# A change to a kernel

A Trainium2 kernel in Tile. Each change is traced through the code before it is run; then its result is given, and at the end why.

## The inputs

From the reference program:

~~~python
kernel_name = 'mk_gnn_preln_d1_gnn_r8_719f78'
~~~

The reference program's inputs, by name, type and shape:

~~~text
x: float32 [12500, 128]
src: int32 [212500]
dst: int32 [212500]
edge_attr_128: float32 [212500, 128]
edge_weight1: float32 [212500, 1]
L0_gnn_Wq: float32 [128, 128]
L0_gnn_bq: float32 [128]
L0_gnn_Wk: float32 [128, 128]
L0_gnn_bk: float32 [128]
L0_gnn_Wv: float32 [128, 128]
L0_gnn_bv: float32 [128]
L0_gnn_Wo: float32 [128, 128]
L0_gnn_bo: float32 [128]
L0_gnn_lam: float32 []
~~~

## The kernel

This version passes the check below. Parts that the changes do not touch are left out, as marked.

~~~python
from contextlib import ExitStack
import concourse.bass as bass
import concourse.tile as tile
from concourse import mybir
# ... lines 5 to 10 stand in the diff
AX = mybir.AxisListType
PSUM = bass.MemoryType.PSUM
DRAM = bass.MemoryType.DRAM
P = 128
HEADS = 8
DIM = 16
SCALE = 0.25
EPS = 1e-5
# ... lines 19 to 21 left out
def tile_sorted_path(ctx: ExitStack, tc: tile.TileContext, flag, x, src, dst, edge_attr, edge_weight,
                     Wq, bq, Wk, bk, Wv, bv, Wo, bo, lam, out):
    nc = tc.nc
    N, F = x.shape
    E = src.shape[0]
    NS = 4
    W = 512
    NJ = W // P
    NC = -(-E // (NS * W))
    Q = NC * W
    RS = Q // P
    NR = NS * RS
    NG = NR // P
    STEP = 3132
    OFF = 49
    MUL, SH = 482, 4
    PAD = 1000000
    assert NR == NG * P and NS * Q - E < Q
    def base(c):
        return (MUL * c) >> SH
    NLOC = base(NC - 1) + P
    NB = -(-N // P)
    NREST = N - (NB - 1) * P
    NQB = -(-NLOC // P)
    NROWS = STEP * (NS - 1) + NQB * P
    EDGE = 32
    FLAG = 1000.0
    OVER = NLOC - STEP
    LEAD = STEP - base(NC - 1)
    FEND = STEP - LEAD
    NFIN = -(-(FEND - OFF) // P)
    FIN0 = FEND - NFIN * P
    TAIL = N - (STEP * (NS - 1) - OFF + FEND)
    assert OVER == 2 * OFF and 0 <= FIN0 <= OFF and LEAD + OVER == P and 0 < TAIL <= P
    consts = ctx.enter_context(tc.tile_pool(name="f_consts", bufs=1))
# ... lines 57 to 63 stand in the diff
    jp = consts.tile([P, P], I32, name="f_jp")
    nc.gpsimd.iota(jp, pattern=[[1, P]], base=0, channel_multiplier=-1)
    ident = consts.tile([P, P], F32, name="f_ident")
    nc.vector.tensor_scalar(ident, jp, 0.0, None, op0=ALU.is_equal)
    col_i = consts.tile([P, P], I32, name="col_i")
    nc.gpsimd.iota(col_i, pattern=[[1, P]], base=0, channel_multiplier=0)
    cols = consts.tile([P, P], F32, name="cols")
    nc.vector.tensor_copy(cols, col_i)
    marked = consts.tile([P, P], F32, name="marked")
    nc.vector.tensor_scalar(marked, cols, FLAG, None, op0=ALU.add)
    row_i = consts.tile([P, 1], I32, name="row_i")
    nc.gpsimd.iota(row_i, pattern=[[0, 1]], base=0, channel_multiplier=1)
    row = consts.tile([P, 1], F32, name="row")
    nc.vector.tensor_copy(row, row_i)
    row_pre = consts.tile([P, 1], F32, name="row_pre")
    nc.vector.tensor_scalar(row_pre, row, float(STEP - base(NC - 1)), None, op0=ALU.add)
    eps = consts.tile([P, 1], F32, name="f_eps")
    nc.vector.memset(eps, EPS)
    ones = consts.tile([P, 1], F32, name="f_ones")
    nc.vector.memset(ones, 1.0)
    gather = consts.tile([P, 3, 32], F32, name="gather")
    spread = consts.tile([P, NS, F], F32, name="spread")
    wT = consts.tile([P, 4, F], F32, name="wT")
    bk_c = consts.tile([P, 1], F32, name="bk_c")
    bv_c = consts.tile([P, 1], F32, name="bv_c")
    bq_c = consts.tile([P, 1], F32, name="bq_c")
    bq_r = consts.tile([P, F], F32, name="bq_r")
    bo_r = consts.tile([P, F], F32, name="bo_r")
    spot = consts.tile([P, NR], I32, name="spot")
    last = consts.tile([P, NC, NS, NJ], F32, name="last")
    table = consts.tile([P, 2, EDGE + NQB * P], F32, name="table")
    edge = ctx.enter_context(tc.tile_pool(name="f_edge", bufs=8))
    GF = E // (P * P)
    RF = E // P - GF * P
    assert GF == NG - 1
    def natural(t, to, shift=0, eng=nc.sync):
        eng.dma_start(to[:, :GF, :],
                      t[shift:shift + GF * P * P].rearrange("(g q p) -> q g p", q=P, p=P))
        e0 = GF * P * P + shift
        eng.dma_start(to[:RF, GF, :], t[e0:e0 + RF * P].rearrange("(q p) -> q p", p=P))
        e0 += RF * P
        eng.dma_start(to[RF:RF + 1, GF, :E - e0], t[None, e0:E])
    with ExitStack() as head:
        small = head.enter_context(tc.tile_pool(name="f_small", bufs=1))
        prep = head.enter_context(tc.tile_pool(name="f_prep", bufs=1))
        node = head.enter_context(tc.tile_pool(name="f_node", bufs=2))
        keep_x = head.enter_context(tc.tile_pool(name="f_keep_x", bufs=1))
        lam_sb = small.tile([1, 1], F32, name="f_lam")
        nc.sync.dma_start(lam_sb, lam[None, :])
        wq_in = small.tile([P, F], F32, name="wq_in")
        nc.scalar.dma_start(wq_in, Wq)
        G = 8
        xs = keep_x.tile([P, NB, F], F32, name="xs")
        nc.gpsimd.memset(xs[:, NB - 1, :], 0.0)
        s_i = prep.tile([P, NG, P], I32, name="s_i")
        nc.gpsimd.memset(s_i[:, GF, :], 0)
        for b0 in range(0, NB, G):
# ... lines 121 to 125 left out
        fill = small.tile([1, NR * P - E], F32, name="fill")
# ... lines 127 to 130 left out
        other = small.tile([1, 1], I32, name="other")
        nc.vector.tensor_scalar(other, lam_sb, 1.0, None, op0=ALU.not_equal)
        power = nc.values_load(other[0:1, 0:1])
        with tc.If(power > 0) as is_one:
            JE = E // P
            lam_all = small.tile([P, 1], F32, name="lam_all")
            nc.sync.dma_start(lam_all, lam[None, :].to_broadcast([P, 1]))
            wt = prep.tile([P, JE + 1], F32, name="mark")
# ... lines 139 to 150 left out
        def turn_weight(i, w_in):
            w_ps = prep_ps.tile([P, 4, P], F32, name="f_t_ps")
            nc.tensor.transpose(w_ps[:, 0, :], w_in, ident)
            nc.scalar.copy(wT[:, i, :], w_ps[:, 0, :])
        def turned(t, r0, nr):
            t_ps = prep_ps.tile([P, 4, P], F32, name="f_t_ps")
            for g in range(nr):
                nc.tensor.transpose(t_ps[:, g, :], t[:, r0 + g, :], ident)
            return t_ps.rearrange("p g q -> p (g q)")
        with tc.manual_schedule():
            turn_weight(0, wq_in)
            r_i = small.tile([P, NG], I32, name="r_i")
            nc.gpsimd.iota(r_i, pattern=[[P, NG]], base=0, channel_multiplier=1)
# ... lines 164 to 166 left out
            d_i = prep.tile([P, NG, P], I32, name="d_i")
            n_i = prep.tile([P, NG, P], I32, name="n_i")
# ... lines 169 to 171 left out
            r_f = small.tile([P, NG], F32, name="r_f")
            nc.vector.tensor_copy(r_f, r_i)
            st = small.tile([P, NG], F32, name="st")
            nc.vector.tensor_scalar(st, r_f, float(RS), None, op0=ALU.is_ge)
            for s in range(2, NS):
                m = small.tile([P, NG], F32, name="f_m")
                nc.vector.tensor_scalar(m, r_f, float(s * RS), None, op0=ALU.is_ge)
                nc.vector.tensor_add(st, st, m)
            win = small.tile([P, NG], F32, name="win")
            nc.vector.scalar_tensor_tensor(win, st, float(-RS), r_f, op0=ALU.mult, op1=ALU.add)
            w_i = small.tile([P, NG], I32, name="w_i")
            nc.vector.tensor_copy(w_i, win)
            w_j = small.tile([P, NG], I32, name="w_j")
            nc.vector.tensor_single_scalar(w_j, w_i, 2, op=ALU.logical_shift_right)
            nc.vector.tensor_scalar(win, w_j, float(MUL), None, op0=ALU.mult)
            nc.vector.tensor_copy(w_i, win)
            nc.vector.tensor_single_scalar(w_j, w_i, SH, op=ALU.logical_shift_right)
            nc.vector.tensor_scalar(win, w_j, float(-OFF), None, op0=ALU.add)
            nc.vector.scalar_tensor_tensor(win, st, float(STEP), win, op0=ALU.mult, op1=ALU.add)
            H = 4
            NH = -(-NB // H)
# ... lines 193 to 199 left out
            for i in range(NH + 3):
                if i < NH:
# ... lines 202 to 210 left out
                    nc.scalar.activation(inv[i][:, :nb], mean[i][:, :nb, 1:2], AF.Sqrt, bias=eps)
                if 1 <= i <= NH:
                    k = i - 1
                    hs[k] = node.tile([P, H, F], F32, name="f_h", bufs=3)
                    for b in range(min(H, NB - k * H)):
# ... lines 216 to 219 left out
                        else:
                            eng = nc.gpsimd if b == 3 or b == 2 and k % 2 else nc.vector
                            eng.tensor_scalar(h, xb, mean[k][:, b, 0:1], inv[k][:, b, :],
                                              op0=ALU.subtract, op1=ALU.mult)
                if i < NH:
                    nc.vector.reciprocal(inv[i][:, :nb], inv[i][:, :nb])
                    nc.vector.scalar_tensor_tensor(off[i][:, :nb], mean[i][:, :nb, 0:1], -1.0,
                                                   inv[i][:, :nb], op0=ALU.mult, op1=ALU.mult)
                if 2 <= i <= NH + 1:
# ... lines 229 to 231 left out
                    for b in range(nk):
                        nc.tensor.transpose(h_ps[k][:, b, :], hs[k][:, b, :], ident)
                    nc.scalar.activation(xs[:, k * H:k * H + nk, :], h_ps[k][:, :nk], AF.Relu)
                if 3 <= i:
# ... lines 236 to 243 left out
                    nc.scalar.copy(qg[:, k % 2 * H:k % 2 * H + nk], q_ps[k][:, :nk])
# ... lines 245 to 257 left out
                if i == 4:
                    w_in = small.tile([P, 3, F], F32, name="f_w_in")
# ... lines 260 to 272 left out
                if i == 8:
                    nc.vector.tensor_scalar(s_f, s_i, float(OFF), None, op0=ALU.add)
                if i >= 10 and i % 2 == 0 and (i - 10) * 2 < NG:
                    g0 = (i - 10) * 2
                    ng = min(4, NG - g0)
                    nc.scalar.copy(spot[:, g0 * P:(g0 + ng) * P], turned(s_f, g0, ng)[:, :ng * P])
            loc = prep.tile([P, NG, P], F32, name="s_i")
            nc.vector.tensor_tensor(loc, d_i, win[:, :, None].to_broadcast([P, NG, P]),
                                    op=ALU.subtract)
            loc_b = prep.tile([P, NG, P], BF, name="loc_b")
            nc.scalar.copy(loc_b, loc)
            nc.sync.dma_start(dl_tab.rearrange("(g q) p -> q g p", q=P), loc_b)
            gap = prep.tile([P, NG, P], F32, name="s_f")
            nc.vector.tensor_tensor(gap, n_i, d_i, op=ALU.subtract)
            end = prep.tile([P, NG, P], F32, name="d_i")
            nc.vector.tensor_scalar(end, gap, 0.0, None, op0=ALU.not_equal)
            far = prep.tile([P, NG, P], F32, name="n_i")
            nc.scalar.mul(far, end, -FAR)
            nc.sync.dma_start(far_tab.rearrange("(g q) p -> q g p", q=P), far)
            while h_sent < NB:
                send_h(nc.sync)
            mark = prep.tile([P, NG, P], F32, name="mark")
            nc.vector.scalar_tensor_tensor(mark, end, FLAG, loc, op0=ALU.mult, op1=ALU.add)
            for g0 in range(0, NG, 4):
                ng = min(4, NG - g0)
                m_ps = turned(mark, g0, ng)
                r = g0 * P
                while r < (g0 + ng) * P:
                    s = r // RS
                    r2 = min((s + 1) * RS, (g0 + ng) * P)
                    nc.scalar.copy(
                        last[:, (r - s * RS) // NJ:(r2 - s * RS) // NJ, s, :],
                        m_ps[:, r - g0 * P:r2 - g0 * P].rearrange("p (c j) -> p c j", j=NJ))
                    r = r2
            t_i = small.tile([P, 1], I32, name="t_i")
            t_f = small.tile([P, 1], F32, name="t_f")
            nc.vector.tensor_single_scalar(t_i, row_i, 4, op=ALU.logical_shift_right)
            nc.vector.tensor_copy(t_f, t_i)
            for i in range(3):
                d = small.tile([P, 32], F32, name="d")
                nc.vector.tensor_scalar(d, cols[:, :32], t_f, float(-8 * i), op0=ALU.subtract,
                                        op1=ALU.add)
                nc.vector.tensor_scalar(gather[:, i, :], d, 0.0, None, op0=ALU.is_equal)
            u_i = small.tile([P, 1], I32, name="u_i")
            u_f = small.tile([P, 1], F32, name="u_f")
            nc.vector.tensor_single_scalar(u_i, row_i, 7, op=ALU.bitwise_and)
            nc.vector.tensor_copy(u_f, u_i)
            c_i = small.tile([P, P], I32, name="c_i")
            c_f = small.tile([P, P], F32, name="c_f")
            nc.vector.tensor_single_scalar(c_i, col_i, 4, op=ALU.logical_shift_right)
            nc.vector.tensor_copy(c_f, c_i)
            same = small.tile([P, P], F32, name="same")
            nc.vector.tensor_scalar(same, c_f, u_f, None, op0=ALU.is_equal)
            for s in range(NS):
                m = small.tile([P, 1], F32, name="m")
                m2 = small.tile([P, 1], F32, name="m2")
                nc.vector.tensor_scalar(m, row, float(32 * s), None, op0=ALU.is_ge)
                nc.vector.tensor_scalar(m2, row, float(32 * s + 24), None, op0=ALU.is_lt)
                nc.vector.tensor_mul(m, m, m2)
                nc.vector.tensor_scalar(spread[:, s, :], same, m, None, op0=ALU.mult)
            worst = small.tile([P, 1], F32, name="worst")
            nc.vector.tensor_reduce(worst, gap.rearrange("q g p -> q (g p)"), AX.X, ALU.min)
            nc.vector.tensor_scalar(worst, worst, 0.0, None, op0=ALU.is_lt)
            outer = small.tile([P, NG, 3], F32, name="outer")
            for i, t in enumerate((0, P - 1, (E - 1) % P)):
                nc.vector.tensor_copy(outer[:, :, i], loc[:, :, t])
            bad = small.tile([P, NG, 3], F32, name="bad")
            nc.vector.tensor_scalar(bad, outer, float(P - 1), None, op0=ALU.is_gt)
            nc.vector.scalar_tensor_tensor(bad, outer, PAD / 2.0, bad, op0=ALU.is_lt, op1=ALU.mult)
            nc.vector.scalar_tensor_tensor(bad, outer, 0.0, bad, op0=ALU.is_lt, op1=ALU.add)
            most = small.tile([P, 1], F32, name="most")
            nc.vector.tensor_reduce(most, bad.rearrange("q g i -> q (g i)"), AX.X, ALU.max)
            nc.vector.tensor_add(worst, worst, most)
            cut = small.tile([NS - 1, 2], I32, name="f_cut")
# ... lines 347 to 349 left out
            long = small.tile([NS - 1, 1], F32, name="long")
            nc.vector.tensor_tensor(long, cut[:, 0:1], cut[:, 1:2], op=ALU.is_equal)
            nc.vector.tensor_add(worst[:NS - 1, :], worst[:NS - 1, :], long)
            sum_ps = prep_ps.tile([P, 4, P], F32, name="f_t_ps")
            nc.tensor.matmul(sum_ps[:1, 0, :1], worst, ones, start=True, stop=True)
            nc.vector.tensor_copy(flag, sum_ps[:1, 0, :1])
    work = ctx.enter_context(tc.tile_pool(name="f_work", bufs=2))
    late = ctx.enter_context(tc.tile_pool(name="f_late", bufs=2))
    ps = ctx.enter_context(tc.tile_pool(name="f_ps", bufs=2, space=PSUM))
    ps1 = ctx.enter_context(tc.tile_pool(name="f_ps1", bufs=1, space=PSUM))
    later = []
    def tab_at(i, c0, n):
# ... lines 362 to 380 stand in the diff
        nc.vector.tensor_mul(r[:, :n], r[:, :n], tab_at(1, c0, n))
    def nodes_out(parts, queues=(nc.sync,)):
        hT = late.tile([P, NS, P], F32, name="hTb")
        xb = late.tile([P, NS, F], F32, name="xb")
        v = late.tile([P, NS, P], F32, name="v")
        y = late.tile([P, NS, F], F32, name="y", bufs=1)
        nb = NS
        def load():
            for b, (n0, (lo, hi), _, _) in enumerate(parts):
                if hi - lo < P:
                    nc.gpsimd.memset(hT[:, b, :], 0.0)
                    nc.gpsimd.memset(xb[:, b, :], 0.0)
                nc.sync.dma_start(hT[:, b, lo:hi], hT_tab[:, n0 + lo:n0 + hi])
                nc.sync.dma_start(xb[lo:hi, b, :], x[n0 + lo:n0 + hi, :])
        def values():
            v_ps = ps1.tile([P, NS, P], F32, name="fin")
            nc.tensor.matmul(v_ps[:, :nb, :], wT[:, 2, :], hT[:, :nb, :], start=True, stop=True)
            return lambda: nc.scalar.activation(v[:, :nb, :], v_ps[:, :nb, :], AF.Identity, bias=bv_c)
        def weigh():
            s_ps = ps1.tile([P, NS, P], F32, name="fin")
            for b, (_, _, _, rs) in enumerate(parts):
# ... lines 402 to 410 left out
        def finish(o_ps):
            nc.vector.tensor_add(y[:, :nb, :], o_ps[:, :nb, :],
                                 bo_r[:, None, :].to_broadcast([P, nb, F]))
            nc.vector.scalar_tensor_tensor(y[:, :nb, :], y[:, :nb, :], SLOPE, y[:, :nb, :],
                                           op0=ALU.mult, op1=ALU.max)
            nc.vector.tensor_add(y[:, :nb, :], y[:, :nb, :], xb[:, :nb, :])
            for b, (n0, _, (lo, hi), _) in enumerate(parts):
                queues[b % len(queues)].dma_start(out[n0 + lo:n0 + hi, :], y[lo:hi, b, :])
        return [load, values, weigh, project]
    class Step:
        def __init__(self, c, j0, n, chunk=None):
            self.c, self.j0, self.n = c, j0, n
            self.chunk = chunk
            self.w = n * P
            self.b0 = base(max(c, 0))
# ... lines 426 to 439 stand in the diff
                r0 = self.e0[s] // P
                for j in range(self.n):
                    nc.gpsimd.indirect_dma_start(
                        out=self.qs[s][:, self.j0 + j, :], out_offset=None, in_=q_tab[:, :],
                        in_offset=bass.IndirectOffsetOnAxis(ap=spot[:, r0 + j:r0 + j + 1], axis=0))
        def load_chunk(self):
# ... lines 446 to 456 stand in the diff
                    r0 = max(s * RS - 1, 0)
                    part = slice(32 * s, 32 * s + 32)
                    nc.sync.dma_start(dl[:, s, :P], dl_tab[r0:r0 + 1].to_broadcast([P, P]))
                    nc.sync.dma_start(far[part, :P], far_tab[r0:r0 + 1].to_broadcast([32, P]))
                    nc.sync.dma_start(att[part, :P], att_tab[r0:r0 + 1].to_broadcast([32, P]))
                nc.gpsimd.memset(far[:32, :P], -FAR)
            else:
                def rows(t):
                    return t.rearrange("(s r) p -> s (r p)", s=NS)[:, c * W:(c + 1) * W]
                nc.sync.dma_start(dl, rows(dl_tab)[None].to_broadcast([P, NS, W]))
                nc.sync.dma_start(far, rows(far_tab)[:, None, :].to_broadcast([NS, 32, W]))
                nc.sync.dma_start(att, rows(att_tab)[:, None, :].to_broadcast([NS, 32, W]))
            for s in range(NS):
                self.qs[s] = edge.tile([P, NJ, F], F32, name="qs")
                self.ea[s] = ea = edge.tile([P, NJ, F], F32, name="ea")
                e0 = self.e0[s]
                here = min(w, E - e0)
                if here < w:
                    assert here < P
                    nc.sync.dma_start(ea[:here, 0, :], edge_attr[e0:E, :])
                    nc.sync.dma_start(ea[here:, 0, :], edge_attr[:P - here, :])
# ... lines 478 to 487 stand in the diff
            for j in range(self.n):
                nc.tensor.transpose(t_ps[:, j, :], self.ea[s][:, self.j0 + j, :], ident)
            self.eT[s] = work.tile([P, NJ, P], F32, name="eT")
            nc.scalar.copy(self.eT[s][:, :self.n], t_ps[:, :self.n])
        def turn_qs(self, s):
            t_ps = ps.tile([P, NJ, P], F32, name="tp")
            for j in range(self.n):
                nc.tensor.transpose(t_ps[:, j, :], self.qs[s][:, self.j0 + j, :], ident)
            self.qsT[s] = work.tile([P, NJ, P], F32, name="qsT", bufs=3)
            nc.scalar.activation(self.qsT[s][:, :self.n], t_ps[:, :self.n], AF.Identity, bias=bq_c)
        def keys(self, s):
            k_ps = ps1.tile([P, NJ, P], F32, name="k_ps")
            nc.tensor.matmul(k_ps[:, :self.n], wT[:, 1, :], self.eT[s][:, :self.n], start=True,
                             stop=True)
            self.k[s] = work.tile([P, NJ, P], F32, name="k")
            nc.scalar.activation(self.k[s][:, :self.n], k_ps[:, :self.n], AF.Identity, bias=bk_c)
# ... lines 504 to 513 stand in the diff
            prod = late.tile([P, 3, W], F32, name="prod", bufs=6)
            k = self.k[s].rearrange("p j q -> p (j q)")[:, :w]
            qs = self.qsT[s].rearrange("p j q -> p (j q)")[:, :w]
            nc.vector.tensor_mul(prod[:, 0, :w], k, qs)
            nc.vector.tensor_mul(prod[:, 1, :w], k, d_ps[:, :w])
            nc.vector.tensor_mul(prod[:, 2, :w], qs, d_ps[:, :w])
            self.prod[s] = prod
        def logits(self):
            w = self.w
            self.l_ps = ps1.tile([P, W], F32, name="l_ps")
            for i in range(3):
                for s in range(self.ns):
                    nc.tensor.matmul(self.l_ps[32 * s:32 * s + 32, :w], gather[:, i, :],
                                     self.prod[s][:, i, :w], start=(i == 0), stop=(i == 2))
        def maxima(self, before):
            w, n = self.w, self.rows
            self.top = top = late.tile([P, W + 1], F32, name="top")
            first = -FAR
            if before is None:
                nc.vector.memset(top[:, 0:1], -FAR)
            else:
                first = before.top[:n, before.w:before.w + 1]
                nc.scalar.copy(top[:n, 0:1], first)
            nc.vector.tensor_tensor_scan(top[:n, 1:w + 1], self.l_ps[:n, :w], self.far[:n, :w], first,
                                         op0=ALU.max, op1=ALU.add)
            self.keep = late.tile([P, W], F32, name="keep")
            self.e = late.tile([P, W], F32, name="e")
# ... lines 541 to 547 left out
        def sums(self, before):
            n, w = self.rows, self.w
            e, keep, att = (t[:n, :w] for t in (self.e, self.keep, self.att))
            self.den = late.tile([P, W], F32, name="den")
            self.num = late.tile([P, W], F32, name="num")
            nc.vector.tensor_mul(att, e, att)
            for t, add in ((self.den, e), (self.num, att)):
                first = 0.0
                if before is not None:
                    first = (before.den if t is self.den else before.num)[:n, before.w - 1:before.w]
                nc.vector.tensor_tensor_scan(t[:n, :w], keep, add, first, op0=ALU.mult, op1=ALU.add)
        def turn_sums(self, t):
            n = self.rows
            b_ps = ps1.tile([P, NJ, P], F32, name="misc")
            for j in range(self.n):
                nc.tensor.transpose(b_ps[:, j, :n], t[:n, j * P:(j + 1) * P], ident[:n, :n])
            tT = late.tile([P, NJ, P], F32, name="tT")
            nc.scalar.copy(tT[:, :self.n, :n], b_ps[:, :self.n, :n])
            self.turned.append(tT)
        def marks(self):
            ns, n = self.ns, self.n
            self.pick = late.tile([P, NS, NJ, P], F32, name="pick", bufs=1)
            at_end = last[:, self.c, :ns, self.j0:self.j0 + n]
            nc.vector.tensor_tensor(self.pick[:, :ns, :n, :],
                                    marked[:, None, None, :].to_broadcast([P, ns, n, P]),
                                    at_end[:, :, :, None].to_broadcast([P, ns, n, P]), op=ALU.is_equal)
# ... lines 574 to 584 left out
    jobs = [(-1, 0, 1)] + [(c, 0, NJ) for c in range(NC - 1)] + [(NC - 1, j, 1) for j in range(NJ)]
    NT = len(jobs)
    steps = {}
# ... lines 588 to 594 left out
    def open_step(t):
        nonlocal next_q
        while next_q < NQB and base(min(max(jobs[t][0], 0) + 4, NC - 1)) + P > next_q * P:
# ... lines 598 to 604 left out
        c, j0, n = jobs[t]
        steps[t] = Step(c, j0, n, steps[t - j0 // n] if j0 else None)
        steps[t].load()
    def finish_nodes(done):
        nonlocal next_fin
        while next_fin < NFIN and FIN0 + (next_fin + 1) * P <= done:
            c0 = FIN0 + next_fin * P
            r = late.tile([P, P], F32, name="ratio", bufs=1)
            blocks = []
            for s in range(NS):
                n0 = s * STEP - OFF + c0
                lo = max(-n0, 0)
                skip = lo if s == 0 or next_fin else OVER - c0
                blocks.append((n0, (lo, P), (skip, P), [(s, r[:, :])]))
            load, *rest = nodes_out(blocks)
            later.extend([load, lambda r=r, c0=c0: ratio(r, c0, P)] + rest)
            next_fin += 1
    with tc.manual_schedule(engines={mybir.EngineType.PE, mybir.EngineType.DVE,
                                     mybir.EngineType.Activation}):
        before = late.tile([P, P], F32, name="before", bufs=1)
# ... lines 625 to 631 stand in the diff
        rest = []
        for t in range(NT + 2):
            now, old, older, oldest = (steps.get(t - i) for i in range(4))
            if t + 1 < NT:
                open_step(t + 1)
            coming = steps.get(t + 1)
            for s in range(NS):
                if s == 0 and oldest is not None and oldest.c >= 0:
                    oldest.keep_ends()
                    finish_nodes(base(jobs[t - 2][0]) if t - 2 < NT else NLOC)
                here = now is not None and s < now.ns
                if here:
                    now.keys(s)
                nxt, s2 = (now, s + 1) if now is not None and s + 1 < now.ns else (coming, 0)
                if nxt is not None and s2 not in nxt.eT:
                    nxt.turn_ea(s2)
                    nxt.turn_qs(s2)
                if here:
                    now.far_q(s)
                if pending is not None:
# ... lines 652 to 658 stand in the diff
                    old.maxima(steps.get(t - 2))
                    old.exps()
                if s == 3 and old is not None:
                    old.sums(steps.get(t - 2))
                if older is not None and older.c >= 0:
                    if s == 0:
                        older.turn_sums(older.den)
# ... lines 666 to 671 left out
            if t == NT - 6:
                ratio(after, -LEAD, P)
                blocks = [(s * STEP - OFF - LEAD, (0, P), (0, P), [(s - 1, before), (s, after)])
                          for s in range(1, NS)]
                blocks.append(((NS - 1) * STEP - OFF + FEND, (0, TAIL), (0, TAIL), [(NS - 1, before)]))
                load, values, *rest = nodes_out(blocks, (nc.sync, nc.scalar))
                later.extend([load, values])
            steps.pop(t - 5, None)
# ... lines 680 to 682 left out
        oldest = steps[NT - 1]
        oldest.keep_ends()
        ratio(before, FEND, NLOC - FEND)
        later.extend(rest)
# ... lines 687 to 689 left out
def tile_general_path(ctx: ExitStack, tc: tile.TileContext, x, src, dst, edge_attr,
                              edge_weight, Wq, bq, Wk, bk, Wv, bv, Wo, bo, lam, out):
    nc = tc.nc
    N, F = x.shape
    E = src.shape[0]
    NH = -(-N // P)
# ... lines 696 to 700 left out
    B = 4
    assert J % B == 0 and 0 < EREST < P
    C = 16
    SB = P * C
    NS = -(-E // (4 * SB))
# ... lines 706 to 708 left out
    consts = ctx.enter_context(tc.tile_pool(name="consts", bufs=1))
    dram = ctx.enter_context(tc.tile_pool(name="dram", bufs=1, space=DRAM))
    q_table = dram.tile([NH * P, F], F32, name="q_table")
    ordered = dram.tile([4 * Q, R], F32, name="ordered")
    states = dram.tile([4 * Q, 3 * R], F32, name="states")
    jp = consts.tile([P, P], I32, name="jp")
    nc.gpsimd.iota(jp, pattern=[[1, P]], base=0, channel_multiplier=-1)
    ident = consts.tile([P, P], F32, name="ident")
    nc.vector.tensor_scalar(ident, jp, 0.0, None, op0=ALU.is_equal)
    ident_b = consts.tile([P, P], BF, name="ident_b")
    nc.vector.tensor_copy(ident_b, ident)
    ident_hi = consts.tile([P, P], BF, name="ident_hi")
    nc.vector.tensor_scalar(ident_hi, ident, float(P), None, op0=ALU.mult)
    earlier = consts.tile([P, P], F32, name="earlier")
    nc.vector.tensor_scalar(earlier, jp, 0.0, None, op0=ALU.is_lt)
    later = consts.tile([P, P], F32, name="later")
    nc.vector.tensor_scalar(later, jp, 0.0, None, op0=ALU.is_gt)
    slots = consts.tile([P, P], BF, name="slots")
    nc.gpsimd.iota(slots, pattern=[[1, P]], base=0, channel_multiplier=0,
                   allow_small_or_imprecise_dtypes=True)
    ones = consts.tile([1, P], F32, name="ones")
    nc.vector.memset(ones, 1.0)
    eps = consts.tile([P, 1], F32, name="eps")
    nc.vector.memset(eps, EPS)
# ... lines 733 to 735 left out
    end = consts.tile([P, NH], F32, name="end")
# ... lines 737 to 755 left out
    with tc.tile_pool(name="wload", bufs=2) as wload, \
            tc.tile_pool(name="wps", bufs=2, space=PSUM) as wps:
        for w, to in ((Wq, wqv[:, 0, :]), (Wv, wqv[:, 1, :]), (Wk, wk), (Wo, wo)):
# ... lines 759 to 761 left out
            nc.tensor.transpose(w_ps, w_in, ident)
            nc.scalar.copy(to, w_ps)
# ... lines 764 to 767 left out
    src_i = edges.tile([P, J + 1], I32, name="src_i")
    dst_i = edges.tile([P, J + 1], I32, name="dst_i")
    att = edges.tile([P, J + 1], F32, name="att")
    dst_f = edges.tile([P, J + 1], F32, name="dst_f")
    lo_b = edges.tile([P, J + 1], BF, name="lo_b")
    hi_b = edges.tile([P, J + 1], BF, name="hi_b")
    with tc.tile_pool(name="prep", bufs=1) as prep:
        nc.vector.memset(dst_i[:, J:], 0)
        per_edge(dst, dst_i)
        part = prep.tile([P, J + 1], I32, name="part")
# ... lines 778 to 780 left out
        part = prep.tile([P, J + 1], I32, name="part2")
# ... lines 782 to 794 left out
    def one_hots(pool, j, nb, p):
        oh_lo = pool.tile([P, B, P], BF, name="oh_lo")
        oh_hi = pool.tile([P, B, NH], BF, name="oh_hi")
        for b in range(nb):
            nc.vector.tensor_scalar(oh_lo[:p, b, :], slots[:p, :], lo_b[:p, j + b:j + b + 1], None,
                                    op0=ALU.is_equal)
            nc.vector.tensor_scalar(oh_hi[:p, b, :], slots[:p, :NH], hi_b[:p, j + b:j + b + 1], None,
                                    op0=ALU.is_equal)
        return oh_lo, oh_hi
    with tc.tile_pool(name="node", bufs=2) as node, \
            tc.tile_pool(name="node_ps", bufs=2, space=PSUM) as node_ps, \
            tc.tile_pool(name="hist", bufs=4) as hist, \
            tc.tile_pool(name="hist_ps", bufs=1, space=PSUM) as hist_ps:
        for lo in range(0, NH, NPART):
# ... lines 809 to 814 left out
            nc.scalar.activation(inv, mean[:, :, 1:2], AF.Sqrt, bias=eps)
            nc.vector.reciprocal(inv, inv)
            q_sb = node.tile([P, NPART, F], F32, name="q_sb")
            for i in range(NPART):
                h = node.tile([P, F], F32, name="h", bufs=3)
                nc.vector.tensor_scalar(h, x_sb[:, lo + i, :], mean[:, i, 0:1], inv[:, i, :],
                                        op0=ALU.subtract, op1=ALU.mult)
                h_ps = node_ps.tile([P, P], F32, name="h_ps")
                nc.tensor.transpose(h_ps, h, ident)
                hT = node.tile([P, P], F32, name="hT", bufs=3)
                nc.scalar.activation(hT, h_ps, AF.Relu)
                qv_ps = node_ps.tile([P, 2, F], F32, name="qv_ps")
                nc.tensor.matmul(qv_ps, ones, bqv, start=True, stop=False)
                nc.tensor.matmul(qv_ps, hT, wqv, start=False, stop=True)
                nc.scalar.copy(q_sb[:, i, :], qv_ps[:, 0, :])
                nc.scalar.copy(v_sb[:, lo + i, :], qv_ps[:, 1, :])
# ... lines 831 to 841 left out
        nc.vector.tensor_tensor_scan(upto, degree, zeros, 0.0, op0=ALU.add, op1=ALU.add)
        before_ps = hist_ps.tile([P, 1], F32, name="before_ps")
        nc.tensor.matmul(before_ps, later, upto[:, NH - 1:NH], start=True, stop=True)
        before = hist.tile([P, 1], F32, name="before", bufs=1)
        nc.vector.tensor_copy(before, before_ps)
        nc.vector.tensor_scalar(end, upto, before, None, op0=ALU.add)
        nc.vector.tensor_sub(start, end, degree)
    def to_rows(pool, at, shape, name):
        p = shape[0]
        a = pool.tile([P] + shape[1:], I32, name=name + "_a")
        b = pool.tile([P] + shape[1:], I32, name=name + "_b")
        c = pool.tile([P] + shape[1:], I32, name=name + "_c")
# ... lines 854 to 860 left out
    with tc.tile_pool(name="work", bufs=3) as work, \
            tc.tile_pool(name="tables", bufs=3) as tables, \
            tc.tile_pool(name="edge_ps", bufs=1, space=PSUM) as edge_ps:
        whole = edge_attr[:J * P, :].rearrange("(p j) f -> p j f", p=P)
        table = start
        for j, nb, p in groups:
            ea = work.tile([P, B, F], F32, name="ea", bufs=4)
            if j < J:
                nc.sync.dma_start(ea, whole[:, j:j + nb, :])
            else:
                nc.sync.dma_start(ea[:p, 0, :], edge_attr[J * P:, :])
            qq = work.tile([P, B, 2, F], F32, name="qq", bufs=4)
# ... lines 873 to 877 left out
            oh_lo, oh_hi = one_hots(work, j, nb, p)
            loT_ps = edge_ps.tile([P, B, P], BF, name="loT_ps")
# ... lines 880 to 889 left out
            loT = work.tile([P, B, P], F32, name="loT", bufs=2)
            nc.scalar.copy(loT[:, :nb, :p], loT_ps[:, :nb, :p])
            first_ps = edge_ps.tile([P, B, NH], F32, name="first_ps")
            nexts = tables.tile([P, B, NH], F32, name="nexts")
            at = work.tile([P, 2, B], F32, name="at")
            for b in range(nb):
# ... lines 896 to 898 left out
                same = work.tile([P, P], F32, name="same", bufs=2)
                nc.vector.scalar_tensor_tensor(same[:p, :p], same_ps[:p, b, :p],
                                               dst_f[:p, j + b:j + b + 1], earlier[:p, :p],
                                               op0=ALU.is_equal, op1=ALU.mult,
                                               accum_out=at[:p, 0, b:b + 1])
            for b in range(nb):
                own = work.tile([P, NH], F32, name="own", bufs=2)
                nc.vector.scalar_tensor_tensor(own[:p], slots[:p, :NH], hi_b[:p, j + b:j + b + 1],
                                               first_ps[:p, b, :], op0=ALU.is_equal, op1=ALU.mult,
                                               accum_out=at[:p, 1, b:b + 1])
            place = work.tile([P, B], I32, name="place")
            nc.vector.tensor_add(place[:p, :nb], at[:p, 0, :nb], at[:p, 1, :nb])
            row = to_rows(work, place[:p, :nb], [p, nb], "row")
            eT_ps = edge_ps.tile([P, B, P], F32, name="eT_ps", bufs=2)
            for b in range(nb):
                nc.tensor.transpose(eT_ps[:, b, :p], ea[:p, b, :], ident[:p, :p])
            eT = work.tile([P, B, P], F32, name="eT", bufs=2)
            nc.scalar.copy(eT[:, :nb, :p], eT_ps[:, :nb, :p])
            k_ps = edge_ps.tile([P, B, F], F32, name="k_ps", bufs=2)
            nc.tensor.matmul(k_ps[:p, :nb, :], ones[:, :p], bk_row[:, :nb, :], start=True, stop=False)
            for b in range(nb):
                nc.tensor.matmul(k_ps[:p, b, :], eT[:, b, :p], wk, start=False, stop=(b == nb - 1))
            prod = work.tile([P, B, 3, F], F32, name="prod", bufs=2)
            nc.vector.tensor_mul(prod[:p, :nb, 0:2, :], qq[:p, :nb, :, :],
                                 k_ps[:p, :nb, None, :].to_broadcast([p, nb, 2, F]))
            nc.vector.tensor_mul(prod[:p, :nb, 2, :], qq[:p, :nb, 0, :], qq[:p, :nb, 1, :])
            line = work.tile([P, B, R], F32, name="line")
            nc.vector.tensor_reduce(line[:p, :nb, :LOG],
                                    prod[:p, :nb].rearrange("p b i (h d) -> p b (i h) d", d=DIM),
                                    AX.X, ALU.add)
            nc.scalar.copy(line[:p, :nb, ATT], att[:p, j:j + nb])
            nc.scalar.copy(line[:p, :nb, DST:],
                           dst_f[:p, j:j + nb, None].to_broadcast([p, nb, R - DST]))
            for b in range(nb):
                put = nc.gpsimd.indirect_dma_start(
                    out=ordered, out_offset=bass.IndirectOffsetOnAxis(ap=row[:p, b:b + 1], axis=0),
                    in_=line[:p, b, :], in_offset=None)
                tc.declare_no_dep(put.ins, group="puts", reason="each edge has a row of its own")
                tc.add_to_no_dep_group("puts", put.ins)
    edges.release()
    W = 512
    NB = W // P
    lists = ordered.rearrange("(g s e c) r -> s e g (c r)", g=4, s=NS, e=P)
    kept = states.rearrange("(g s e c) r -> s e g c r", g=4, s=NS, e=P)
    with tc.tile_pool(name="scan", bufs=2) as scan, \
            tc.tile_pool(name="scan_ps", bufs=2, space=PSUM) as scan_ps, \
            tc.tile_pool(name="back_ps", bufs=2, space=PSUM) as back_ps:
        last_d, last_m, last_den, last_num = None, None, None, None
        for s in range(NS):
            ls = scan.tile([P, 4, C, R], F32, name="ls", bufs=3)
            nc.sync.dma_start(ls.rearrange("p g c r -> p g (c r)"), lists[s])
            for c0 in range(0, C, NB):
# ... lines 951 to 957 left out
                l_ps = scan_ps.tile([P, W], F32, name="l_ps")
                a_ps = scan_ps.tile([P, W], F32, name="a_ps")
                d_ps = scan_ps.tile([P, W], F32, name="d_ps")
                for b in range(NB):
                    cols = slice(b * P, (b + 1) * P)
                    nc.tensor.transpose(l_ps[:, cols], logit[:, b, :], ident)
                    nc.tensor.transpose(a_ps[:, cols], weight[:, b, :], ident)
                    nc.tensor.transpose(d_ps[:, cols], node_id[:, b, :], ident)
                d = scan.tile([P, W + 1], F32, name="d")
                m = scan.tile([P, W + 1], F32, name="m")
                if last_d is None:
                    nc.vector.memset(d[:, 0:1], -1.0)
                    nc.vector.memset(m[:, 0:1], 0.0)
                else:
                    nc.scalar.copy(d[:, 0:1], last_d)
                    nc.scalar.copy(m[:, 0:1], last_m)
                nc.scalar.copy(d[:, 1:], d_ps)
                cut = scan.tile([P, W], F32, name="cut")
                nc.vector.tensor_tensor(cut, d[:, 1:], d[:, :W], op=ALU.not_equal)
                far = scan.tile([P, W], F32, name="far")
                nc.scalar.mul(far, cut, -FAR)
                nc.vector.tensor_tensor_scan(m[:, 1:], far, l_ps, m[:, 0:1], op0=ALU.add, op1=ALU.max)
                fall = scan.tile([P, W], F32, name="fall")
                nc.gpsimd.tensor_tensor(fall, m[:, :W], far, op=ALU.add)
                nc.gpsimd.tensor_tensor(fall, fall, m[:, 1:], op=ALU.subtract)
                keep = scan.tile([P, W], F32, name="keep")
                nc.scalar.activation(keep, fall, AF.Exp, scale=SCALE)
                e = scan.tile([P, W], F32, name="e")
                nc.vector.tensor_sub(e, l_ps, m[:, 1:])
                nc.scalar.activation(e, e, AF.Exp, scale=SCALE)
                ew = scan.tile([P, W], F32, name="ew")
                nc.vector.tensor_mul(ew, e, a_ps)
                den = scan.tile([P, W], F32, name="den")
                num = scan.tile([P, W], F32, name="num")
                nc.vector.tensor_tensor_scan(den, keep, e, 0.0 if last_den is None else last_den,
                                             op0=ALU.mult, op1=ALU.add)
                nc.vector.tensor_tensor_scan(num, keep, ew, 0.0 if last_num is None else last_num,
                                             op0=ALU.mult, op1=ALU.add)
                last_d, last_m = d[:, W:], m[:, W:]
                last_den, last_num = den[:, W - 1:], num[:, W - 1:]
                ts = scan.tile([P, 4, NB, 3, R], F32, name="ts", bufs=3)
                for i, t in enumerate((m[:, 1:], den, num)):
                    t_ps = back_ps.tile([P, NB, 4, R], F32, name="t_ps")
                    for b in range(NB):
                        nc.tensor.transpose(t_ps[:, b].rearrange("p g r -> p (g r)"),
                                            t[:, b * P:(b + 1) * P], ident)
                    nc.scalar.copy(ts[:, :, :, i, :].rearrange("p g b r -> p b g r"), t_ps)
                nc.sync.dma_start(kept[s, :, :, c0:c0 + NB, :].rearrange("e g c r -> e g (c r)"),
                                  ts.rearrange("p g b i r -> p g (b i r)"))
    with tc.tile_pool(name="ends", bufs=1) as ends, \
            tc.tile_pool(name="fin", bufs=2) as fin, \
            tc.tile_pool(name="fin_ps", bufs=2, space=PSUM) as fin_ps:
        valid = ends.tile([P, 4, NH], F32, name="valid")
        pen = ends.tile([P, 4, NH], F32, name="pen")
        spot = ends.tile([P, 4, NH], I32, name="spot")
        some = ends.tile([P, NH], F32, name="some")
        nc.vector.tensor_scalar(some, degree, 0.0, None, op0=ALU.is_gt)
        for g in range(4):
            s_g = fin.tile([P, NH], F32, name="s_g")
            e_g = fin.tile([P, NH], F32, name="e_g")
            nc.vector.tensor_scalar(s_g, start, float(g * Q), None, op0=ALU.max)
            nc.vector.tensor_scalar(e_g, end, float((g + 1) * Q), None, op0=ALU.min)
            nc.vector.tensor_tensor(valid[:, g, :], e_g, s_g, op=ALU.is_gt)
            nc.vector.scalar_tensor_tensor(spot[:, g, :], e_g, -1.0, valid[:, g, :], op0=ALU.add,
                                           op1=ALU.mult)
        nc.vector.tensor_scalar(pen, valid, -1.0, FAR, op0=ALU.add, op1=ALU.mult)
        rows = to_rows(ends, spot, [P, 4, NH], "rows")
        for lo in range(0, NH, NFIN):
# ... lines 1026 to 1067 left out
            for i in range(0, NFIN, B):
                nb = min(B, NFIN - i)
                h_ps = fin_ps.tile([P, B, P], F32, name="h_ps")
                for b in range(nb):
                    nc.tensor.transpose(h_ps[:, b, :], h[:, i + b, :], ident)
                hT = fin.tile([P, B, P], F32, name="hT")
                nc.scalar.copy(hT[:, :nb], h_ps[:, :nb])
                o_ps = fin_ps.tile([P, B, F], F32, name="o_ps")
                nc.tensor.matmul(o_ps[:, :nb, :], ones, bo_row[:, :nb, :], start=True, stop=False)
                for b in range(nb):
                    nc.tensor.matmul(o_ps[:, b, :], hT[:, b, :], wo, start=False, stop=(b == nb - 1))
# ... lines 1079 to 1087 left out
def kernel_body(tc: tile.TileContext, *args):
    with tc.tile_pool(name="flag", bufs=1) as pool:
# ... lines 1090 to 1117 left out
~~~

## The check

Each version is built for the chip and then run in the instruction-level simulator with its race detector on. The run must end, and the outputs must be finite and agree with the reference within bounds. A version can fail by a data race, a semaphore race, a deadlock, NaN or inf, wrong values, a read of memory that it has not written, or a refusal by the build. The simulator fills memory that was never written with NaN and refuses most reads of bytes that still belong to an earlier tile. Tile gives a tile its slot at its first write; tiles of one tag take their slots in the order in which the code first writes them, while other ready work may be reordered; a deadlock over slots is found when the kernel is built. The race detector takes semaphore waits and drains, with what follows from them, as order. Queue order serves between TensorE's matmuls and transposes, except in the row-tile case below; on another engine it does not order a compute instruction's write after an earlier compute instruction's read, whatever the distance. It also counts as data races, when nothing orders them, two engines on one PSUM bank and 32-partition quadrant, reads included; two matmuls from different row tiles of one tiling mode into one bank and quadrant; and two Pool instructions in which different Q7 cores both read or both write the same 16 partitions, the cores being counted from each operand's start partition. A wait on an engine's compute instruction covers its earlier compute instructions. Most reads of SBUF or PSUM bytes last written under another tensor's name are refused, padding included.

## Change 1, to the kernel above

~~~diff
--- before.py
+++ after.py
@@ -5,6 +5,7 @@
 from concourse._compat import with_exitstack
 F32 = mybir.dt.float32
 BF = mybir.dt.bfloat16
+FR = mybir.dt.float32r
 I32 = mybir.dt.int32
 AF = mybir.ActivationFunctionType
 ALU = mybir.AluOpType
@@ -57,7 +58,7 @@
     dram = ctx.enter_context(tc.tile_pool(name="f_dram", bufs=1, space=DRAM))
     q_tab = dram.tile([NROWS, F], F32, name="q_tab")
     hT_tab = dram.tile([P, NB * P], F32, name="hT_tab")
-    qp_tab = dram.tile([NQB * P, NS, 3 * F], BF, name="qp_tab")
+    qp_tab = dram.tile([NQB * P, NS, 2 * F], F32, name="qp_tab")
     dl_tab = dram.tile([NR, P], BF, name="dl_tab")
     far_tab = dram.tile([NR, P], F32, name="far_tab")
     att_tab = dram.tile([NR, P], F32, name="att_tab")
@@ -362,19 +363,16 @@
         return table[:, i, EDGE + c0:EDGE + c0 + n]
     def split_q(k):
         q = work.tile([P, NS, F], F32, name="sq", bufs=1)
-        parts = work.tile([P, NS, 3, F], BF, name="parts", bufs=1)
-        rest = work.tile([P, NS, F], F32, name="rest", bufs=1)
+        parts = work.tile([P, NS, 2, F], FR, name="parts", bufs=1)
         for s in range(NS):
             r0 = s * STEP + k * P
             nc.sync.dma_start(q[:, s, :], q_tab[r0:r0 + P, :])
         return [
             lambda: nc.vector.tensor_add(q, q, bq_r[:, None, :].to_broadcast([P, NS, F])),
             lambda: nc.scalar.copy(parts[:, :, 0, :], q),
-            lambda: nc.vector.tensor_sub(rest, q, parts[:, :, 0, :]),
-            lambda: nc.scalar.copy(parts[:, :, 1, :], rest),
-            lambda: nc.vector.tensor_sub(parts[:, :, 2, :], rest, parts[:, :, 1, :]),
+            lambda: nc.vector.tensor_sub(parts[:, :, 1, :], q, parts[:, :, 0, :].bitcast(F32)),
             lambda: nc.sync.dma_start(qp_tab[k * P:(k + 1) * P].rearrange("r s f -> r (s f)"),
-                                      parts.rearrange("p s i f -> p (s i f)"))]
+                                      parts.bitcast(F32).rearrange("p s i f -> p (s i f)"))]
     def ratio(r, c0, n):
         nc.vector.tensor_scalar(r[:, :n], tab_at(0, c0, n), 1e-30, None, op0=ALU.max)
         nc.vector.reciprocal(r[:, :n], r[:, :n])
@@ -426,14 +424,14 @@
             self.e0 = [max(s * Q - P, 0) if c < 0 else s * Q + c * W + j0 * P for s in range(NS)]
             self.ns = sum(e < E for e in self.e0)
             self.rows = 32 * self.ns
-            self.ea, self.qs, self.eT, self.k, self.qsT, self.d_ps, self.prod = ({} for _ in range(7))
+            self.ea, self.qs, self.eT, self.k, self.qsT, self.d_ps, self.prod, self.hot = ({} for _ in range(8))
             self.turned = []
         def load(self):
             c, o = self.c, self.j0 * P
             if self.chunk is None:
                 self.load_chunk()
             else:
-                for name in ("ea", "qs", "qw", "dl", "far_all", "att_all"):
+                for name in ("ea", "qs", "qw", "hot", "far_all", "att_all"):
                     setattr(self, name, getattr(self.chunk, name))
             self.far, self.att = (t[:, o:o + self.w] for t in (self.far_all, self.att_all))
             for s in range(self.ns):
@@ -446,11 +444,11 @@
             c = self.c
             n = NJ if c >= 0 else 1
             w = n * P
-            self.qw = work.tile([P, NS, 3, F], BF, name="qw")
+            self.qw = work.tile([P, NS, 2, F], FR, name="qw")
             self.dl = dl = work.tile([P, NS, W], BF, name="dl")
             self.far_all = far = work.tile([P, W], F32, name="far")
             self.att_all = att = work.tile([P, W], F32, name="att")
-            nc.sync.dma_start(self.qw.rearrange("p s i f -> p (s i f)"),
+            nc.sync.dma_start(self.qw.bitcast(F32).rearrange("p s i f -> p (s i f)"),
                               qp_tab[self.b0:self.b0 + P].rearrange("r s f -> r (s f)"))
             if c < 0:
                 for s in range(NS):
@@ -478,10 +476,11 @@
                 else:
                     nc.sync.dma_start(ea[:, :n, :],
                                       edge_attr[e0:e0 + w, :].rearrange("(j p) f -> p j f", p=P))
-        def one_hot(self):
+        def one_hot(self, h):
             if self.chunk is None:
                 w = W if self.c >= 0 else P
-                nc.vector.tensor_scalar(self.dl[:, :, :w], self.dl[:, :, :w],
+                self.hot[h] = work.tile([P, 2, W], FR, name="hot")
+                nc.vector.tensor_scalar(self.hot[h][:, :, :w], self.dl[:, 2 * h:2 * h + 2, :w],
                                         row if self.c >= 0 else row_pre, None, op0=ALU.is_equal)
         def turn_ea(self, s):
             t_ps = ps.tile([P, NJ, P], F32, name="tp")
@@ -504,10 +503,10 @@
         def far_q(self, s):
             w = self.w
             self.d_ps[s] = ps.tile([P, W], F32, name="qd")
-            for i in range(3):
+            for i in range(2):
                 nc.tensor.matmul(self.d_ps[s][:, :w], self.qw[:, s, i, :],
-                                 self.dl[:, s, self.j0 * P:self.j0 * P + w],
-                                 start=(i == 0), stop=(i == 2))
+                                 self.hot[s // 2][:, s % 2, self.j0 * P:self.j0 * P + w],
+                                 start=(i == 0), stop=(i == 1))
         def products(self, s):
             w = self.w
             d_ps = self.d_ps[s]
@@ -625,7 +624,7 @@
         after = late.tile([P, P], F32, name="after", bufs=1)
         nc.gpsimd.memset(before, 0.0)
         open_step(0)
-        steps[0].one_hot()
+        steps[0].one_hot(0)
         steps[0].turn_ea(0)
         steps[0].turn_qs(0)
         pending = None
@@ -652,7 +651,9 @@
                     pending[0].products(pending[1])
                 pending = (now, s) if here else None
                 if s == 2 and coming is not None:
-                    coming.one_hot()
+                    coming.one_hot(0)
+                if s == 0 and now is not None:
+                    now.one_hot(1)
                 if s == 1 and old is not None:
                     old.logits()
                 if s == 2 and old is not None:
~~~

### Trace

1. The diff, hunk by hunk.
 - Adds `FR = float32r`.
 - `qp_tab` (DRAM) becomes `[NQB*P, NS, 2F]` F32.
 - `split_q`: `parts` becomes `[P,NS,2,F]` FR, `rest` goes, and the third part goes.
 - `Step` gains a dict `hot`; chunk sharing passes `hot` in place of `dl`.
 - `load_chunk`: `qw` becomes `[P,NS,2,F]` FR, loaded through a `bitcast(F32)`.
 - `one_hot(h)`: writes a new tile of tag `hot`, `[P,2,W]` FR, from `dl[:, 2h:2h+2]`, instead of writing `dl` in place.
 - `far_q`: two matmuls instead of three, moving operand `hot[s // 2][:, s % 2]`.
 - Prologue: `one_hot(0)`. Main loop: `coming.one_hot(0)` at s=2 and `now.one_hot(1)` at s=0.

2. `qp_tab` layout. One row holds 4·2·128 = 1024 F32 elements. The writer flattens `parts` as `p (s i f)`, 4·2·128 = 1024, and the reader flattens `qw` the same way. The destination `r (s f)` with f = 256 also gives 1024. Both DMA sides are F32 after the bitcast, so there is no casting DMA on the sync queue. The layout agrees.

3. Arithmetic of the split. `scalar.copy(parts[:, :, 0, :], q)` writes the rounded high part, and `tensor_sub(parts[:, :, 1, :], q, hi)` writes the remainder. The hot operand is 0 or 1, exact at any precision. Two float32r parts replace three bf16 parts. How many bits float32r keeps the Trainium skill does not say. Whatever the high part loses goes to the low part, so the residual is that of a second rounding. Nothing printed points to wrong values here. Each matmul has FR on both sides, and moves at most 512 columns into one bank.

4. Does `far_q` accumulate correctly? `range(2)`, `start=(i == 0)`, `stop=(i == 1)`: the group opens and closes once in `qd`. PSUM tiles keep their shape and tag, so banks do not change.

5. Who writes `hot` before its reads? Prologue: `steps[0].one_hot(0)` writes hot[0] for s=0,1. At t=0, s=0, `far_q(0)` reads `hot[0][:, 0]`, then `now.one_hot(1)` writes hot[1]. At s=1 `far_q(1)` reads `hot[0][:, 1]`; at s=2 `far_q(2)` reads `hot[1][:, 0]`, already written; s=3 reads `hot[1][:, 1]`. For c=-1 only `:w` with w = 128 is written, and `far_q` reads 128 columns from j0=0. No unwritten byte is read.

6. Do two slots of `hot` suffice? First writes go 0.hot0, 0.hot1, 1.hot0 (t=0, s=2), 1.hot1 (t=1, s=0). The third takes the slot of 0.hot0, last read by `far_q(1)` at s=1, earlier in code. The fourth takes that of 0.hot1, last read by `far_q(3)` at t=0. A middle trip repeats this. In the last chunk the four one-block steps share one dict through `setattr`, because `self.chunk is None` fails for the later three and nothing new is allocated. At that chunk's first step hot[1] is filled at s=0; the later steps read `j0*P` = 128, 256, 384 of columns written with w = W. No slot cycle arises.

7. Does dropping `dl` from the shared names matter? `self.dl` is read only in `one_hot` under `self.chunk is None`, which the chunk owner satisfies. Its final read is `one_hot(1)` at s=0 of its own trip, so the two `dl` slots turn over sooner than before.

8. Space. Growth is a new 4 KiB tag with two buffers plus wider `qw` and `parts`, so the sum has to be formed. Constants first: `OVER == 2*OFF` demands base(NC-1) = 3132 - 128 + 98 = 3102; 482·103 = 49646, shifted right by 4, is 3102, so NC = 104, Q = 53248, RS = 416, NR = 1664, NG = 13, NLOC = 3230, NQB = 26. F = HEADS·DIM = 128.

9. Bytes per partition, pools live together after `head` closes.
 - `f_consts`: five `[P,P]` tiles 2560; eight one-column tiles at 32 bytes 256; `gather` 384; `spread` 2048; `wT` 2048; `bq_r`, `bo_r` 1024; `spot` 6656; `last` 104·4·4·4 = 6656; `table` 2·(32+3328)·4 = 26880. Sum 48512.
 - `f_edge`, 8 buffers: `qs` 16384, `ea` 16384. Sum 32768.
 - `f_work`, new: `sq` 2048, `parts` 4096, `qw` 8192, `dl` 8192, `far` 4096, `att` 4096, `hot` 8192, `eT` 4096, `qsT` 6144, `k` 4096. Sum 53248.
 - `f_late`: `hTb`, `xb`, `v` 12288; `y` 2048; `prod` 6·6144 = 36864; `top` 2·2080 = 4160; `keep`, `e`, `den`, `num`, `tT` 20480; `pick` 8192; `ratio`, `before`, `after` 1536. Sum 85568.
 Total 48512 + 32768 + 53248 + 85568 = 220096, before any tile in the left-out lines.

10. Is that beyond the limit? The Trainium skill's SBUF page gives 224 KiB active less 16 KiB of descriptor scratch, about 208 KiB = 212992 bytes. The new visible total is 7104 bytes over.

11. Does the passing version agree with this count? Its `f_work` had `parts` 3072, `rest` 2048, `qw` 6144 and no `hot`: 53248 - 1024 + 2048 - 2048 - 8192 = 44032. The total was 210880, which is 2112 bytes under 212992. So the count is consistent with the passing build, and the change adds 9216 bytes to a room of at most 2112. Unseen tiles only shrink that room.

12. Could some of these pools not overlap? `f_consts`, `f_edge`, `f_work` and `f_late` are all entered on `ctx` of the same function and stay open to its end; `head` is closed before `f_work` opens, so it is not counted. Nothing printed frees any of the four. No buffer count is lowered elsewhere in the diff.

13. Weighing. Order, slots, indices and the split all close. The SBUF sum does not: about 214.9 KiB is asked of about 208 KiB, and allocation happens in the build, before any run. The remaining doubt is the exact usable figure. The forecast is that the build will refuse the kernel for lack of SBUF space.

Verdict before the run: the build refuses it (chance of passing: 7 in 100).

### Result

The version was refused by the build.

~~~text
ValueError: Not enough space for pool "f_late" with 83.5625 kb per partition, max_allocated=0 in MemoryType.SB. There was 76.4375 kb per partition left
  Pool allocated at kernel.py:358
  line 1115, in kernel: kernel_body(tc, *args)
  line 1090, in kernel_body: with tc.tile_pool(name="flag", bufs=1) as pool:
~~~

## Trying a fix

Steps 9 to 11 found this fault. The 83.5625 kb asked for "f_late" are step 9's 85568 bytes; 76.4375 kb are left, so 7296 bytes are missing, 192 more than step 10 counted. A repair must free that much while keeping `hot` and both float32r parts.

~~~diff
--- before.py
+++ after.py
@@ -94,5 +94,5 @@
     last = consts.tile([P, NC, NS, NJ], F32, name="last")
     table = consts.tile([P, 2, EDGE + NQB * P], F32, name="table")
-    edge = ctx.enter_context(tc.tile_pool(name="f_edge", bufs=8))
+    edge = ctx.enter_context(tc.tile_pool(name="f_edge", bufs=7))
     GF = E // (P * P)
     RF = E // P - GF * P
@@ -446,5 +446,5 @@
             w = n * P
             self.qw = work.tile([P, NS, 2, F], FR, name="qw")
-            self.dl = dl = work.tile([P, NS, W], BF, name="dl")
+            self.dl = dl = work.tile([P, NS, W], BF, name="dl", bufs=1)
             self.far_all = far = work.tile([P, W], F32, name="far")
             self.att_all = att = work.tile([P, W], F32, name="att")
@@ -626,4 +626,5 @@
         open_step(0)
         steps[0].one_hot(0)
+        steps[0].one_hot(1)
         steps[0].turn_ea(0)
         steps[0].turn_qs(0)
@@ -651,8 +652,6 @@
                     pending[0].products(pending[1])
                 pending = (now, s) if here else None
-                if s == 2 and coming is not None:
-                    coming.one_hot(0)
-                if s == 0 and now is not None:
-                    now.one_hot(1)
+                if s >= 2 and coming is not None:
+                    coming.one_hot(s - 2)
                 if s == 1 and old is not None:
                     old.logits()
~~~

One `dl` buffer and seven `f_edge` buffers each free 4096 bytes, leaving 896 spare. Both `one_hot` calls now precede the next `dl` load in code, and `hot[1]` is rewritten after `far_q(3)`. The seventh `ea` or `qs` slot belongs to a tile turned one trip earlier. So no slot waits on later code. What remains is a fault in the float32r operands that the space error hid; it seems less likely than a pass. Chance of passing: 80 in 100.

The patched version passed the check.

The pass confirms that freeing 8192 bytes closes the shortage, and that the float32r parts and `hot` agree with the reference; the patched version was not run on a chip. The patch cures the fault, keeping both. It gives up some overlap: the next `dl` load waits for both `one_hot` calls, and `ea` and `qs` lose one buffer each. No run tested the moved `one_hot(1)` or either buffer count alone.

## Why change 1 failed

The rule is that all pools open together share one partition's room. The Trainium skill's SBUF page puts it at about 208 KiB: 224 KiB active less 16 KiB of descriptor scratch. Before the change the kernel fitted with 1920 bytes to spare, because `one_hot` overwrote `dl` in place and the parts were BF.

On a chip. The build refuses this version, so no program exists and nothing reaches a chip.

The trace in hindsight. The forecast was right, and steps 9 to 11 decided it. The real excess is 192 bytes above the visible one. Step 11's "at most 2112" holds. The three visible sums before "f_late" and the room left add to 212800 bytes, so the usable figure of step 10 is at most 192 bytes too high, and step 13's doubt over it does not matter here. The patched version keeps `qw` and `split_q` as changed, and its pass supports steps 2 to 4. It moves `one_hot(1)` and lowers the `dl` count, so it does not test the order of steps 5 to 7 as it stood in the change. In step 8, F = 128 was taken from HEADS·DIM, and the late sum of step 9, which the message matches exactly, supports it.

To carry over. When a change adds a tag or a buffer, or makes a tile larger by its shape or dtype, in an SBUF pool of a nearly full kernel, add up every pool open together in bytes, for the old version as well as the new, and compare the growth with the room that was left.
